# Delta-rule attention, expert mixture, linear recurrence and gated feed-forward stack

A Trainium2 kernel in raw Bass, and a series of changes to it. Each change is traced through the code, then its result is given.

The kernel takes four sequences of 1024 tokens in `NT` = 8 tiles of `W` = 512 columns. In a lead-in of `LEAD` = 5 tiles, queries, keys and values are projected, normalised and packed, while the first 12 of 19 weight pieces pass through the two buffers `ws0` and `ws1` and are split into high and low F32R parts. `schedule` then interleaves the last three preparations (`ramps`) with `dense` and `tails` stages, first unrolled and then in a `Fori` loop. Each engine runs its own instruction stream, and cumulative semaphore counts order them; the names in `START` carry a credit of one. Many SBUF tensors overlay one another, and the eight PSUM banks are shared between stages, so the same counts also say when a buffer or bank is free.

## The inputs

The reference program's inputs, by name, type and shape:

~~~text
L0_attn_hidden_states: float32 [4, 1024, 128]
L0_attn_Wq: float32 [128, 128]
L0_attn_Wk: float32 [128, 128]
L0_attn_Wv: float32 [128, 128]
L0_attn_conv_q: float32 [128, 4]
L0_attn_conv_k: float32 [128, 4]
L0_attn_conv_v: float32 [128, 4]
L0_attn_Wb: float32 [4, 128]
L0_attn_Wmix: float32 [4, 128]
L0_attn_norm_w: float32 [32]
L0_attn_Wo: float32 [128, 128]
L0_ffn_router_w: float32 [8, 128]
L0_ffn_w1: float32 [8, 256, 128]
L0_ffn_w2: float32 [8, 128, 256]
L1_attn_a_param: float32 [128]
L1_attn_w_in: float32 [8, 16, 16]
L1_attn_w_a: float32 [8, 16, 16]
L1_ffn_w1_w: float32 [512, 128]
L1_ffn_w1_s: float32 [512]
L1_ffn_w2_w: float32 [512, 128]
L1_ffn_w2_s: float32 [512]
L1_ffn_h1_w: float32 [512, 512]
L1_ffn_h1_s: float32 [512]
L1_ffn_h2_w: float32 [512, 512]
L1_ffn_h2_s: float32 [512]
L1_ffn_w3_w: float32 [128, 512]
L1_ffn_w3_s: float32 [128]
~~~

## The kernel

This version passes the check below. Parts that the changes do not touch are left out, as marked.

~~~python
from contextlib import ExitStack
import numpy as np
import concourse.bass as bass
import concourse.mybir as mybir
from concourse.alu_op_type import AluOpType as ALU
F32 = mybir.dt.float32
F32R = mybir.dt.float32r
U32 = mybir.dt.uint32
ACT = mybir.ActivationFunctionType
AX = mybir.AxisListType
B, L, D = 4, 1024, 128
NH, DK, C = 4, 32, 32
TOK = 128
NT = L // TOK
W = B * TOK
CN = TOK // C
CT = B * CN
NC = NT * CT
TAPS = 4
HALO = TAPS - 1
E, HID = 8, 256
HC = HID // 128
FF = 512
FC = FF // 128
LN_EPS, RMS_EPS, L2_EPS = 1e-5, 1e-5, 1e-6
WF = 2 * FF + 2 * FC * FF + FC * 128
WM = 2 * E * HID
PIECE = 512
NPIECE = (WM + WF) // PIECE
PIECES = ((0, 1), (2, 3), (4, 5), (6, 7, 8), (9, 10, 11), (12,), (13, 14, 15), (16, 17, 18))
PIECE_BUF = tuple(p % 2 for p in range(NPIECE))
LEAD = 5
SK, SQ, SV, SATT, SKT, SVT = range(6)
NPACK = 6
C_ID, C_MEAN, C_HEAD, C_CAUSAL, C_EYE, C_SEL = 0, 128, 256, 384, 416, 448
N_CONST = C_SEL + E
V_S1, V_S2, V_HS1, V_HS2, V_S3, V_NORM, V_AP = 0, 4, 8, 12, 16, 17, 18
V_EPS, V_L2E, N_VEC = 19, 20, 21
def build(nc, io):
    ctx = ExitStack()
    with ctx:
        top = [(nc.sbuf_base + 63) // 64 * 64]
        def cols(shape):
            n = 4
            for d in shape[1:]:
                n *= d
            return (n + 31) // 32 * 32
        def over(name, shape, dt, at):
            return nc.alloc_sbuf_tensor_at(name, shape, dt, offset=at)
        def sb(name, shape, dt=F32):
            at = top[0]
            top[0] += cols(shape)
            return over(name, shape, dt, at)
        def ps(name):
            return ctx.enter_context(nc.psum_tensor(name, [128, 512], F32))
        def sem(name):
            return ctx.enter_context(nc.semaphore(name))
# ... lines 58 to 87 left out
        f1, f2, f3 = (sb(n, [128, W]) for n in ("f1", "f2", "f3"))
        pk = sb("pk", [128, CT, NPACK, C])
        xt = sb("xt", [128, B, TOK + HALO])
        xv = xt[:, :, HALO:HALO + TOK]
        at_xth = top[0]
        xth = sb("xth", [128, B, TOK + HALO], F32R); xtl = sb("xtl", [128, B, TOK + HALO], F32R)
        at_xs = top[0]
        xs = sb("xs", [128, B, TOK + HALO])
        ws = [sb("ws0", [128, PIECE])]
        tb = sb("tb", [128, B, CN, C])
        texp = sb("texp", [128, 2, B, NH, C])
        spread = sb("spread", [128, 8, NH, C])
        sexp = sb("sexp", [128, B, NH, DK])
        qpc = sb("qpc", [128, B, 2, C])
        tmp = sb("tmp", [128, 256])
        at_fa = top[0]
        fah = sb("fah", [128, FC, W], F32R); fal = sb("fal", [128, FC, W], F32R)
        at_fb = top[0]
        fbh = sb("fbh", [128, FC, W], F32R); fbl = sb("fbl", [128, FC, W], F32R)
        wmh = sb("wmh", [128, WM], F32R); wml = sb("wml", [128, WM], F32R)
        wfh = sb("wfh", [128, WF], F32R);
        at_wfl = top[0]
        wfl = sb("wfl", [128, WF], F32R)
        assert top[0] <= nc.sbuf_usable_end, top[0]
        wqkv = over("wqkv", [128, 3, 128], F32, temps)
        conv = over("conv", [128, 3, TAPS, 128], F32, temps + 2048)
        wtap = over("wtap", [128, 3, TAPS, 128], F32, at_x)
        wtaph = over("wtaph", [128, 3, TAPS, 128], F32R, at_f)
        wtapl = over("wtapl", [128, 3, TAPS, 128], F32R, at_x3)
        i1 = at_wfl
        kkp = over("kkp", [128, 2 * CT, C], F32, at_fa)
        apm02 = over("apm", [128, C, C], F32, at_fa + 4096)
        apms = [apm02, over("apm1", [128, C, C], F32, at_x), apm02, over("apm3", [128, C, C], F32, at_xth)]
        tpms = [over("tpm", [128, C, C], F32, at_fa + 8192), over("tpm3", [128, C, C], F32, at_xs)]
        ttps = [over("ttp", [128, 2 * CT, C], F32, at_fa + 12288), over("ttp3", [128, 2 * CT, C], F32, at_xth)]
        ws.append(over("ws1", [128, PIECE], F32, temps + 6144))
        bank = [ps(f"bank{i}") for i in range(8)]
        xsh = [xth, over("xth1", [128, B, TOK + HALO], F32R, temps)]
        xsl = [xtl, over("xtl1", [128, B, TOK + HALO], F32R, temps + 2112)]
        pk1, pk2 = (over(n, [128, CT, NPACK, C], F32, at) for n, at in (("pk1", i1), ("pk2", at_fb)))
        pks = [pk, pk1, pk2, pk1] + [pk2] * 4
        kq = [[a1[:, :], a2[:, :]], [over(n, [128, W], F32, at_fb + 12288 + 2048 * i)[:, :] for i, n in enumerate(("k1", "q1"))]]
        squ = [[a3[:, :], a4[:, :]], [hf[:, 0, :], hf[:, 1, :]]]
        btanh = [a5[:, :], yg[:, 0, :]]
        btran = [oT[:, :], yg[:, 1, :]]
        kspread = [[spread[:, :, :, :], texp[:, :, :, :, :].rearrange("p s b h c -> p (s b) h c")],
                   [gb[:, :, :].rearrange("p s (g h c) -> p (s g) h c", h=NH, c=C),
                    over("spread1", [128, 8, NH, C], F32, at_fb + 12288)[:, :, :, :]]]
        O_G, O_U, O_H1, O_H2, O_W3 = 0, FF, 2 * FF, 2 * FF + FC * FF, 2 * FF + 2 * FC * FF
        O_UP, O_DN = 0, E * HID
        NM = WM // PIECE
        def up_or_down(p):
            return (O_DN + p * PIECE) % WM
        def dense_part(p):
            return O_W3 if p == NM else 3072 + (p - NM - 1) * PIECE if p < NM + 5 else (p - NM - 5) * PIECE
        def buf_of(p):
            return ws[PIECE_BUF[p]]
        def loaded(p):
            return S[f"ws_in{PIECE_BUF[p]}"], 16 * (PIECE_BUF[:p].count(PIECE_BUF[p]) + 1)
        CENTRED = tuple(range((WM - O_DN) // PIECE)) + (NM,)
        def part_of(p, moe, ff):
            o = up_or_down(p) if p < NM else dense_part(p)
            return (moe if p < NM else ff)[:, o:o + PIECE]
        def high_of(p):
            return part_of(p, wmh, wfh)
        def low_of(p):
            return part_of(p, wml, wfl)
        names = """w_in cst_in conv_in x_in pk_stored pk_loaded tb_in fw_in ws_in0 ws_in1 ws_hi ws_lo xs_in tt_stored
            ws_sum ws_mean ws_cen s3_row s3_read cen_ready w3_scaled wo_sum wo_mean wo_cen
            wtap_f wtap_hi wtap_done xt_hi xt_ready
            beta_proj qkv_proj qkv_act sq_done ss_done rs_ln rs_act kq_done kt_done vt_done kexp_done gram_done
            bt_ready beta_tmp beta_tok_done gram_read
            inv_in tinit t_mul t_step t_turned t_ready s_zero sp_step
            texp_ready m2_done wu_ready m4_done qp_step os_done s_ready o_copied
            mixl_done mix_act mix_o o_ready osq_done oss_done ors_done og_done wo_done x1_hi
            r_done lg_ready tk1 tk2 tk3 tk4 tk5 th_done tk6 tk7 gate_ready gtp_done gt_hi gt_ready
            gbp_done gb_ready up_done gelu_done hi1 lo0 lo1 dn_done yg_ready acc_ready
            lru_proj lru_t lru_a lru_m lru_l lru_mult lru_gx lru_b lru_scan hst_ready x3_hi x3_ready
            g_done u_done g_act glu_f glu_hi fa_ready h1_done h1_act h1_hi fb_ready h2_done h2_act h2_hi f2_ready
            w3_done out_stored""".split()
        S = {n: sem(n) for n in names}
        for n in "1234":
            for k in ("d", "sq", "var", "rs", "x"):
                S[k + n] = sem(f"ln{n}_{k}")
        S["y3"], S["mu3"] = sem("ln3_y"), sem("ln3_mu")
        START = """m2_done wu_ready qp_step os_done s_ready o_copied x1 d2
            dn_done lo0 lo1 gelu_done yg_ready acc_ready gb_ready w3_done gt_ready rs3 d3 lg_ready mix_act
            hst_ready out_stored fa_ready h1_done h2_done fb_ready x4 o_ready rs4 d4 x3_ready
            g_act glu_f""".split()
        CREDIT = {n: 1 for n in START}
        def after(name, n):
            return S[name], n + CREDIT.get(name, 0)
        block = ctx.enter_context(nc.Block())
        V, A, P, G = nc.vector, nc.scalar, nc.tensor, nc.gpsimd
        def rep(ap, axis, n):
            shape = list(ap.shape)
            shape[axis] = n
            return ap.broadcast_to(shape)
        def heads(n):
            return rep(cst[:, C_HEAD:C_HEAD + 128].rearrange("p (o h c) -> p o h c", o=1, h=NH), 1, n)
        def f32(ap):
            return ap.bitcast(F32)
        def by_seq(ap):
            return ap.rearrange("p (b n) -> p b n", b=B)
        LN_EXP = "natural_log_exp_and_others"
        def by_chunk(ap):
            return ap.rearrange("p (c i) -> p c i", c=CT)
        def need(eng, name, n):
            if n > 0:
                eng.wait_ge(S[name], n)
        def slot(t):
            return 1 if t % 2 == 0 or t >= LEAD else 0
        def x_slot(t):
            return 1 if t % 2 == 0 and t < LEAD else 0
        def last_in(which, t):
            return max([p for p in range(t) if which(p) == which(t)], default=-1)
        def steps(half):
            return range(0, 16) if half == 0 else range(16, C - 1)
        def pack_slot(t):
            return 0 if t == 0 else 1 if t in (1, 3) else 2
        def schedule(eng, ramps, dense, tails):
            ramps[0](0, LEAD)
            ramps[1](0, LEAD + 1)
            dense(0, 1, None)
            ramps[2](0, 1, LEAD + 2)
            dense(1, 2, None, 1)
            tails(0, 1, 2, None, 2)
            dense(2, 3, 0, 3)
            tails(1, 2, 3, 0, 4)
            dense(3, 4, 1, 5)
            with eng.Fori(3, NT - 2) as t:
                tails(t - 1, t, t + 1, t - 2)
                dense(t + 1, t + 2, t - 1)
# ... lines 221 to 228 left out
        def _(sp):
            def load_x(t):
                sp.dma_start(xt[:, :, :], io["xh"][:, bass.ds(t * B, B), :]).then_inc(S["x_in"], 16)
            def load_tb(t):
                sp.dma_start(tb[:, :, :, :].rearrange("p b n c -> p (b n) c"),
                             io["tt"][:, bass.ds(t * CT, CT), :]).then_inc(S["tb_in"], 16)
            def load_tile(t):
                sp.wait_ge(*after("o_ready", t))
                sp.dma_start(pk[:, :, 1:, :], io["pack"][:, bass.ds(t * CT, CT), :, :]).then_inc(S["pk_loaded"], 16)
                load_tb(t)
                sp.wait_ge(S["wo_done"], t)
                load_x(t)
            def store_out(t):
                sp.wait_ge(*after("x4", t + 1))
                sp.dma_start(io["out"][:, bass.ds(t * W, W)], f1[:, :]).then_inc(S["out_stored"], 16)
            def load_xs(t):
                need(sp, "beta_proj", t)
                need(sp, "xt_ready", t)
                sp.dma_start(xs[:, :, :], io["xh"][:, t * B:(t + 1) * B, :]).then_inc(S["xs_in"], 16)
            def load_piece(p):
                need(sp, "ws_lo", max([q + 1 for q in range(p) if PIECE_BUF[q] == PIECE_BUF[p]], default=0))
# ... lines 250 to 252 left out
            def store_pack(t):
# ... lines 254 to 256 left out
                need(sp, "pk_stored", 16 * (t - 1))
                sp.dma_start(io["pack"][:, t * CT:(t + 1) * CT, :, :], pks[t][:, :, 1:, :]).then_inc(S["pk_stored"], 16)
            def store_tt(p):
                need(sp, "t_ready", p + 1)
                need(sp, "tt_stored", 16 * p)
                sp.dma_start(io["tt"][:, 2 * p * CT:2 * (p + 1) * CT, :], ttps[p // 3][:, :, :]).then_inc(S["tt_stored"], 16)
            sp.dma_start(wqkv[:, :, :], io["wqkv"]).then_inc(S["conv_in"], 16)
            sp.dma_start(conv[:, :, :, :], io["conv"]).then_inc(S["conv_in"], 16)
            load_xs(0)
            sp.dma_start(wsm[:, :, :], io["wsm"]).then_inc(S["w_in"], 16)
            sp.dma_start(vec[:, :], io["vec"]).then_inc(S["w_in"], 16)
            sp.dma_start(cst[:, :], io["cst"]).then_inc(S["cst_in"], 16)
            sp.dma_start(wr[:, :], io["wr"]).then_inc(S["fw_in"], 16)
            sp.dma_start(iota[:, :], io["iota"]).then_inc(S["fw_in"], 16)
            for p in PIECES[0]:
                load_piece(p)
# ... lines 273 to 284 left out
            def load_next(t):
                sp.wait_ge(S["tt_stored"], 16 * t)
                sp.wait_ge(S["pk_stored"], 16 * t)
                load_tile(t)
            def ramp1(a, s):
# ... lines 290 to 293 left out
            def ramp2(a, s):
                for p in PIECES[s][:2]:
                    load_piece(p)
                load_xs(s + 1)
                load_next(a + 1)
                store_tt(1)
                for p in PIECES[s][2:] + PIECES[s + 1][:2]:
                    load_piece(p)
                store_pack(s)
            def ramp3(m, a, s):
                load_next(a + 1)
                store_pack(s)
            def dense(m, a, f, inv=0):
                if isinstance(m, int) and m == 0:
                    load_piece(PIECES[NT - 1][2])
                if inv == 1:
                    store_tt(2)
                if inv == 5:
                    store_tt(3)
                    sp.wait_ge(S["tt_stored"], 64)
            def tails(f, m, a, l, inv=0):
                if a is not None and (not isinstance(a, int) or a < NT - 1):
                    if isinstance(a, int) and a == 3:
                        sp.wait_ge(S["tt_stored"], 48)
                    load_tile(a + 1)
                if l is not None:
# ... lines 320 to 323 left out
        def _(pe):
            def mm(out, lhsT, rhs, start=True, stop=True, skip=False):
                return P.matmul(out, lhsT, rhs, start=start, stop=stop, skip_group_check=skip)
# ... lines 327 to 330 left out
            def flat(ap):
                return ap.rearrange("p h c -> p (h c)")
            def beta(t):
                pe.wait_ge(S["xs_in"], 16 * t + 16)
                if t < LEAD:
                    need(pe, "bt_ready", t)
                    bk = 3
                else:
                    need(pe, "gram_read", 2 * t)
                    if t == NT - 1:
                        pe.wait_ge(*after("gb_ready", E))
                    bk = 7
                mm(by_seq(bank[bk][:, :]), wsm[:, 0, :], xs[:, :, HALO:HALO + TOK]).then_inc(S["beta_proj"], 1)
            def project(t, m):
                pe.wait_ge(S["xt_ready"], t + 1)
                if t < LEAD:
                    need(pe, "qkv_act", 3 * (t - 1) + m + 1)
                elif m < 2:
                    need(pe, "rs_ln", 2 * (t - 1) + m + 1)
                    if t == NT - 1:
                        pe.wait_ge(*after("gelu_done", 3 * E))
                else:
                    need(pe, "gram_read", 2 * (t - 1) + 1)
                    if t == NT - 1:
                        pe.wait_ge(*after("yg_ready", E))
                o = m if t < LEAD else 4 + m
                xh, xl = xsh[x_slot(t)], xsl[x_slot(t)]
                for k in range(TAPS):
                    i = mm3(by_seq(bank[o][:, :]), wtaph[:, m, k, :], wtapl[:, m, k, :],
                            xh[:, :, k:k + TOK], xl[:, :, k:k + TOK], start=k == 0, stop=k == TAPS - 1)
                i.then_inc(S["qkv_proj"], 1)
            def squares(t):
                for m in range(2):
                    pe.wait_ge(S["sq_done"], 2 * t + m + 1)
                    need(pe, "rs_ln", 2 * (t - 1) + m + 1)
                    mm(bank[4 + m][:, :], head_w, squ[slot(t)][m]).then_inc(S["ss_done"], 1)
            def gram(t, g):
                pe.wait_ge(S["kq_done"], 2 * t + 2)
                pe.wait_ge(S["kexp_done"], 2 * t + g + 1)
                need(pe, "gram_read", 2 * (t - 1) + g + 1)
                if t >= LEAD:
                    pe.wait_ge(*((S["bt_ready"], t + 1) if g else (S["qkv_act"], 3 * t + 3)))
                for c in range(8):
                    i = mm(bank[6 + g][:, c * 64:(c + 1) * 64], flat(kspread[slot(t)][g][:, c, :, :]),
                           flat(pks[t][:, g * 8 + c, SK:SQ + 1, :]))
                i.then_inc(S["gram_done"], 1)
            pe.wait_ge(S["w_in"], 32)
            pe.wait_ge(S["wtap_done"], 1)
            beta(0)
            for m in range(3):
                project(0, m)
            pe.wait_ge(S["cst_in"], 16)
            mm(bank[6][:, 0:D], vec[:, V_S3:V_S3 + 1].broadcast_to([128, 128]), ident).then_inc(S["s3_row"], 1)
            pe.wait_ge(S["s3_read"], 1)
# ... lines 385 to 392 left out
            pe.wait_ge(S["s_zero"], 1)
            pe.wait_ge(S["fw_in"], 32)
            pe.wait_ge(S["qkv_act"], 3 * LEAD)
            pe.wait_ge(S["bt_ready"], LEAD)
            def mean_product(n, t, src, bk):
                pe.wait_ge(S["y" + n], t + 1)
                mm(bank[bk][:, :], mean_w, src[:, :]).then_inc(S["mu" + n], 1)
            def var_product(n, t, src, bk):
                pe.wait_ge(S["sq" + n], t + 1)
                mm(bank[bk][:, :], mean_w, src[:, :]).then_inc(S["var" + n], 1)
            def delta_wu(t, n):
                pe.wait_ge(S["texp_ready"], CN * t + n + 1)
                pe.wait_ge(S["pk_loaded"], 16 * t)
                pe.wait_ge(*after("wu_ready", CN * t + n))
                for b in range(B):
                    i = mm(bank[0][:, b * 64:(b + 1) * 64], flat(texp[:, n % 2, b, :, :]),
                           flat(pk[:, b * CN + n, SKT:SVT + 1, :]))
                i.then_inc(S["m2_done"], 1)
# ... lines 411 to 422 left out
            def delta_state(t, n):
                k = CN * t + n
                pe.wait_ge(*after("qp_step", 2 * k + 2))
                pe.wait_ge(*after("s_ready", k))
                for b in range(B):
                    i = mm(bank[2][:, b * 64:(b + 1) * 64], flat(sexp[:, b, :, :]),
                           flat(qpc[:, b, :, :]), start=False, stop=b == B - 1, skip=True)
                i.then_inc(S["os_done"], 1)
            def up(t, e):
                pe.wait_ge(*after("x1", t + 1))
                for c in range(HC):
                    pe.wait_ge(*after("gelu_done", 3 * (E * t + e) - 1 + c if e else 3 * E * t))
                    o = O_UP + e * HID + c * 128
                    mm3(bank[4 + c][:, :], wmh[:, o:o + 128], wml[:, o:o + 128], x1h[:, :], x1l[:, :])\
                        .then_inc(S["up_done"], 1)
            def gate_rows(t, e):
                pe.wait_ge(*after("gt_ready", t + 1))
                pe.wait_ge(*after("gb_ready", E * t + e))
                mm(bank[7][:, :], sel[:, e:e + 1].broadcast_to([128, 128]), gtT[:, :]).then_inc(S["gbp_done"], 1)
# ... lines 442 to 451 left out
            def mix_gate(a):
                pe.wait_ge(S["x_in"], 16 * a + 16)
                mm(by_seq(bank[3][:, :]), wsm[:, 1, :], xv).then_inc(S["mixl_done"], 1)
            def head_sums(a):
                pe.wait_ge(S["osq_done"], a + 1)
                pe.wait_ge(*after("o_copied", CN * a + CN))
                mm(bank[2][:, :], head_w, a2[:, :]).then_inc(S["oss_done"], 1)
            def attention_out(a):
                pe.wait_ge(S["og_done"], a + 1)
                mm(by_seq(bank[3][:, :]), centre_w[:, :], xv, stop=False)
                mm(bank[3][:, :], wsm[:, 2, :], a3[:, :], start=False).then_inc(S["wo_done"], 1)
            def attention_var(a):
                pe.wait_ge(S["ors_done"], 2 * a + 2)
                var_product("1", a, a2, 2)
# ... lines 466 to 469 left out
            def router(a):
                pe.wait_ge(*after("x1", a + 1))
                for b in range(B):
                    i = mm(bank[2][:, b * E:(b + 1) * E], x1[:, b * TOK:(b + 1) * TOK], wr[:, :])
                i.then_inc(S["r_done"], 1)
# ... lines 475 to 479 left out
            def ramp1(a, s):
# ... lines 481 to 483 left out
                project(s, 1)
                delta_attn(a, 0)
                delta_state(a, 0)
                delta_wu(a, 1)
                project(s, 2)
                delta_attn(a, 1)
                delta_state(a, 1)
                delta_wu(a, 2)
                squares(s)
                delta_attn(a, 2)
                delta_state(a, 2)
                delta_wu(a, 3)
                gram(s, 0)
                mix_gate(a)
                delta_attn(a, 3)
                delta_state(a, 3)
                gram(s, 1)
                project(s + 1, 0)
                project(s + 1, 1)
            def ramp2(a, s):
                pe.wait_ge(S["wo_cen"], 1)
                pe.wait_ge(S["cen_ready"], 1)
                head_sums(a)
                squares(s)
                beta(s)
                attention_out(a)
                attention_var(a)
                project(s, 2)
                gram(s, 0)
                router(a)
                gram(s, 1)
                gate_turn(a)
            def ramp3(m, a, s):
                head_sums(a)
                var_product("2", m, m2, 1)
                project(s, 0)
                project(s, 1)
                attention_out(a)
                lru_gates(m)
                squares(s)
                attention_var(a)
                project(s, 2)
                beta(s)
                router(a)
                pe.wait_ge(S["lru_t"], 2 * m + 2)
                mean_product("3", m, m1, 0)
                gram(s, 0)
                gram(s, 1)
                gate_turn(a)
                var_product("3", m, m2, 1)
                pe.wait_ge(*after("d3", m + 1))
                pe.wait_ge(*after("rs3", 2 * m + 1))
            def dense(m, a, f, inv=0):
                if a is not None:
                    pe.wait_ge(*after("lg_ready", a))
                    delta_wu(a, 0)
                if isinstance(m, int) and m in (0, 1):
                    pe.wait_ge(S["ws_lo"], WM // PIECE)
                    pe.wait_ge(S["rs_ln"], 2 * (LEAD + 2 + m))
                    pe.wait_ge(S["gram_read"], 2 * (LEAD + 2 + m))
                for e in range(E):
                    if m is not None:
                        up(m, e)
                        gate_rows(m, e)
                    if e == 0 and f is not None:
                        output_product(f)
                    if a is not None:
                        (delta_state if e % 2 else delta_attn)(a, e // 2)
                    if a is not None and e == 4:
                        mix_gate(a)
                    if m is not None and e:
                        if f is not None and e == 1:
                            pe.wait_ge(*after("d4", f + 1))
                        down(m, e - 1)
                    if a is not None and e % 2 and e < E - 1:
                        delta_wu(a, e // 2 + 1)
                    if f is not None and e == E - 1:
                        if a is not None:
                            pe.wait_ge(*after("mix_act", a + 1))
                        var_product("4", f, f2, 3)
                if m is not None:
                    down(m, E - 1)
            def output_product(f):
                for c in range(FC):
                    pe.wait_ge(S["f2_ready"], FC * f + c + 1)
                    w = O_W3 + c * 128
                    i = mm3(bank[6][:, :], wfh[:, w:w + 128], wfl[:, w:w + 128], fah[:, c, :], fal[:, c, :],
                            start=c == 0, stop=c == FC - 1)
                i.then_inc(S["w3_done"], 1)
# ... lines 573 to 590 left out
            def tails(f, m, a, l, inv=0):
                if f is not None:
                    last = f + 2 if m is not None else NT
                    if isinstance(f, int) and f == 0:
                        pe.wait_ge(S["ws_lo"], NPIECE)
                    pe.wait_ge(*after("x3_ready", f + 1))
                    pe.wait_ge(*after("gelu_done", 3 * E * last))
# ... lines 598 to 647 left out
        def _(act):
# ... lines 649 to 652 left out
            def heads_in(t, m):
                s, p = slot(t), last_in(slot, t)
                act.wait_ge(S["qkv_proj"], 3 * t + m + 1)
                bk = bank[m if t < LEAD else 4 + m]
                if t == NT - 1 and m == 0:
                    act.wait_ge(*after("dn_done", E))
                    act.wait_ge(*after("yg_ready", E))
                if m < 2:
                    need(act, "kq_done", 2 * p + 2)
                    need(act, "gram_done", 2 * p + 2)
                    A.activation(kq[s][m], bk[:, :], ACT.Silu).then_inc(S["qkv_act"], 1)
                    act.wait_ge(S["qkv_act"], 3 * t + m + 1)
                    A.activation(squ[s][m], kq[s][m], ACT.Square).then_inc(S["sq_done"], 1)
                else:
                    need(act, "pk_stored", 16 * last_in(pack_slot, t))
                    A.activation(pks[t][:, :, SV, :], by_chunk(bk[:, :]), ACT.Silu).then_inc(S["qkv_act"], 1)
            def beta_in(t):
                act.wait_ge(S["beta_proj"], t + 1)
                need(act, "beta_tmp", last_in(slot, t) + 1)
                if t == NT - 1:
                    act.wait_ge(*after("d2", 1))
                A.activation(btanh[slot(t)], bank[3 if t < LEAD else 7][:, :], ACT.Tanh, scale=0.5).then_inc(S["bt_ready"], 1)
            def norms_ln(t):
                s = slot(t)
                for m in range(2):
                    act.wait_ge(S["ss_done"], 2 * t + m + 1)
                    A.activation(squ[s][m], bank[4 + m][:, :], ACT.Ln, bias=l2e).then_inc(S["rs_ln"], 1)
            def norms_exp(t):
                s = slot(t)
                for m in range(2):
                    act.wait_ge(S["rs_ln"], 2 * t + m + 1)
                    A.activation(squ[s][m], squ[s][m], ACT.Exp, scale=-0.5).then_inc(S["rs_act"], 1)
            def key_spread(t, g):
                s, p = slot(t), last_in(slot, t)
                act.wait_ge(S["kq_done"], 2 * t + 1 + g)
                need(act, "gram_done", 2 * p + g + 1)
                for h in range(NH):
                    i = A.activation(kspread[s][g][:, :, h, :], pks[t][:, g * 8:(g + 1) * 8, SK, :], ACT.Copy,
                                     scale=head_w[:, h * DK:h * DK + 1])
                i.then_inc(S["kexp_done"], 1)
            act.wait_ge(S["w_in"], 32)
            for t in range(LEAD):
                for m in range(3):
# ... lines 696 to 705 left out
            def square(n, t, src, dst):
                act.wait_ge(*after("d" + n, t + 1))
                A.activation(dst[:, :], src[:, :], ACT.Square).then_inc(S["sq" + n], 1)
            def rstd_ln(n, t, bk, dst):
                act.wait_ge(S["var" + n], t + 1)
                A.activation(dst[:, :], bank[bk][:, :], ACT.Ln, bias=eps).then_inc(S["rs" + n], 1)
            def rstd_exp(n, t, dst):
                act.wait_ge(*after("rs" + n, 2 * t + 1) if n in "34" else (S["rs" + n], 2 * t + 1))
                A.activation(dst[:, :], dst[:, :], ACT.Exp, scale=-0.5).then_inc(S["rs" + n], 1)
            def mix_tanh(a):
# ... lines 716 to 718 left out
            def head_squares(a):
                act.wait_ge(*after("o_ready", a + 1))
                A.activation(a2[:, :], a1[:, :], ACT.Square).then_inc(S["osq_done"], 1)
# ... lines 722 to 761 left out
            def ramp2(a, s):
                head_squares(a)
                heads_in(s, 1)
                A.preload_act_table_set(LN_EXP)
                head_ln(a)
                norms_ln(s)
                head_exp(a)
                norms_exp(s)
                key_spread(s, 0)
                attention_square(a)
                rstd_ln("1", a, 2, a4)
                rstd_exp("1", a, a4)
                key_spread(s, 1)
                heads_in(s, 2)
                beta_in(s)
                gate_tanh(a)
# ... lines 778 to 851 left out
            def tails(f, m, a, l, inv=0):
                F_, M_, A_, L_ = f is not None, m is not None, a is not None, l is not None
# ... lines 854 to 962 left out
            def ramp2(a, s):
                solve_init(2)
                solve(2, range(8))
                t_spread(a + 1, 0)
                t_spread(a + 1, 1)
                solve(2, range(8, 24))
            def ramp3(m, a, s):
                t_spread(a + 1, 0)
                t_spread(a + 1, 1)
# ... lines 972 to 1023 left out
        def _(dve):
            tt, ts, stt = V.tensor_tensor, V.tensor_scalar, V.scalar_tensor_tensor
            dve.wait_ge(S["conv_in"], 32)
            tt(wtap[:, :, :, :], rep(wqkv[:, :, :].rearrange("p m (o n) -> p m o n", o=1), 2, TAPS),
               conv[:, :, :, :], ALU.mult).then_inc(S["wtap_f"], 1)
            dve.wait_ge(S["wtap_hi"], 1)
            tt(wtapl[:, :, :, :], wtap[:, :, :, :], f32(wtaph[:, :, :, :]), ALU.subtract).then_inc(S["wtap_done"], 1)
            def split_x(t):
                x = x_slot(t)
                dve.wait_ge(S["xs_in"], 16 * t + 16)
                need(dve, "qkv_proj", 3 * last_in(x_slot, t) + 3)
                V.tensor_copy(xsh[x][:, :, :], xs[:, :, :]).then_inc(S["xt_hi"], 1)
                dve.wait_ge(S["xt_hi"], t + 1)
                tt(xsl[x][:, :, :], xs[:, :, :], f32(xsh[x][:, :, :]), ALU.subtract).then_inc(S["xt_ready"], 1)
            def unit_rows(t):
                s = slot(t)
                pack = pks[t]
                need(dve, "pk_stored", 16 * last_in(pack_slot, t))
                for m in range(2):
                    dve.wait_ge(S["rs_act"], 2 * t + m + 1)
                    tt(pack[:, :, SK + m, :], by_chunk(kq[s][m]), by_chunk(squ[s][m]), ALU.mult).then_inc(S["kq_done"], 1)
                dve.wait_ge(S["kq_done"], 2 * t + 1)
                V.transpose(pack[:, :, SKT, :], pack[:, :, SK, :]).then_inc(S["kt_done"], 1)
            def value_rows(t):
                pack = pks[t]
                dve.wait_ge(S["qkv_act"], 3 * t + 3)
                V.transpose(pack[:, :, SVT, :], pack[:, :, SV, :]).then_inc(S["vt_done"], 1)
            def beta_rows(t):
                s = slot(t)
                dve.wait_ge(S["bt_ready"], t + 1)
                V.transpose(btran[s], btanh[s]).then_inc(S["beta_tmp"], 1)
                dve.wait_ge(S["beta_tmp"], t + 1)
                ts(beta_tok[:, t * CT:(t + 1) * CT], btran[s][:, 0:W:C], 0.5, 0.5, ALU.mult, ALU.add)\
                    .then_inc(S["beta_tok_done"], 1)
            def gram_rows(t, g):
                pack = pks[t]
                bk = bank[6 + g][:, :].rearrange("p (c s i) -> p c s i", c=8, s=2)
                dve.wait_ge(S["gram_done"], 2 * t + g + 1)
                dve.wait_ge(S["beta_tok_done"], t + 1)
                need(dve, "inv_in", t // 2)
                c0 = t % 2 * CT + g * 8
                tt(pack[:, g * 8:(g + 1) * 8, SATT, :], bk[:, :, 1, :],
                   rep(causal.rearrange("p (o i) -> p o i", o=1), 1, 8), ALU.mult)
                tt(kkp[:, c0:c0 + 8, :], bk[:, :, 0, :],
                   rep(beta_tok[:, t * CT + g * 8:t * CT + g * 8 + 8].rearrange("p (c o) -> p c o", o=1), 2, C),
                   ALU.mult).then_inc(S["gram_read"], 1)
            def solve_in(p):
                dve.wait_ge(S["gram_read"], 4 * p + 4)
                if p == 2:
                    dve.wait_ge(S["t_turned"], 1)
                V.transpose(apms[p][:, :, :], kkp[:, :, :].rearrange("p c j -> p j c")).then_inc(S["inv_in"], 1)
            def solve_out(p):
                ttp = ttps[p // 3]
                dve.wait_ge(S["t_step"], (C - 1) * (p + 1))
                if p:
                    dve.wait_ge(S["tt_stored"], 16 * p)
                    dve.wait_ge(S["texp_ready"], CN)
                V.transpose(ttp[:, :, :].rearrange("p c i -> p i c"), tpms[p // 3][:, :, :]).then_inc(S["t_turned"], 1)
                dve.wait_ge(S["t_turned"], p + 1)
                tt(ttp[:, :, :], ttp[:, :, :],
                   rep(beta_tok[:, 2 * p * CT:2 * (p + 1) * CT].rearrange("p (c o) -> p c o", o=1), 2, C), ALU.mult)\
                    .then_inc(S["t_ready"], 1)
            def centre_rows(w, total, name, count):
                V.tensor_reduce(total, w, AX.X, ALU.add).then_inc(S[name + "_sum"], 1)
                dve.wait_ge(S[name + "_sum"], count)
                ts(total, total, -1.0 / D, None, ALU.mult).then_inc(S[name + "_mean"], 1)
                dve.wait_ge(S[name + "_mean"], count)
                tt(w, w, rep(total.rearrange("p (g o) -> p g o", o=1), 2, D), ALU.add).then_inc(S[name + "_cen"], 1)
            def split_pieces(pieces):
                for p in pieces:
                    dve.wait_ge(*loaded(p))
                    if p in CENTRED:
                        w = buf_of(p)[:, :].rearrange("p (g o) -> p g o", o=D)
                        if p == NM:
                            tt(w, w, rep(s3row[:, :].rearrange("p (g o) -> p g o", g=1), 1, FC), ALU.mult)\
                                .then_inc(S["w3_scaled"], 1)
                            dve.wait_ge(S["w3_scaled"], 1)
                        i = CENTRED.index(p)
                        centre_rows(w, wsum[:, 4 * i:4 * i + 4], "ws", i + 1)
                        dve.wait_ge(S["ws_cen"], i + 1)
                    V.tensor_copy(high_of(p), buf_of(p)[:, :]).then_inc(S["ws_hi"], 1)
                    dve.wait_ge(S["ws_hi"], p + 1)
                    tt(low_of(p), buf_of(p)[:, :], f32(high_of(p)), ALU.subtract).then_inc(S["ws_lo"], 1)
            n_sp = [0]
            ap = vec[:, V_AP:V_AP + 1]
# ... lines 1109 to 1113 left out
            def softplus_log():
                n_sp[0] = 2
                dve.wait_ge(S["sp_step"], 2)
                sp_op(ts(col(2), col(1), 2.0, None, ALU.add))
                sp_op(V.reciprocal(col(3), col(2)))
                sp_op(tt(col(4), col(1), col(3), ALU.mult))
                sp_op(tt(col(5), col(4), col(4), ALU.mult))
                sp_op(ts(col(6), col(5), 1.0 / 17, 1.0 / 15, ALU.mult, ALU.add))
                for k in (13, 11, 9, 7, 5, 3, 1):
                    sp_op(tt(col(7), col(6), col(5), ALU.mult))
                    sp_op(ts(col(6), col(7), 1.0 / k, None, ALU.add))
                sp_op(tt(col(7), col(6), col(4), ALU.mult))
                sp_op(ts(col(8), ap, 0.0, None, ALU.max))
                sp_op(stt(col(9), col(7), 2.0, col(8), ALU.mult, ALU.add))
                sp_op(ts(col(10), col(9), -4.0, None, ALU.mult))
                sp_op(ts(col(11), col(9), -8.0, None, ALU.mult))
            split_x(0)
            dve.wait_ge(S["w_in"], 32)
            stt(col(0), ap, -1.0, ap, ALU.mult, ALU.max).then_inc(S["sp_step"], 1)
            dve.wait_ge(S["cst_in"], 16)
            V.tensor_copy(sel[:, :], cst[:, C_SEL:C_SEL + E])
            tt(centre_w[:, :], ident, mean_w, ALU.subtract).then_inc(S["cen_ready"], 1)
            V.memset(f32(gtT[:, :]), 0.0)
            V.memset(sexp[:, :, :, :], 0.0)
            V.memset(hst[:, :], 0.0).then_inc(S["s_zero"], 1)
            dve.wait_ge(S["s3_row"], 1)
            V.tensor_copy(s3row[:, :], bank[6][:, 0:D]).then_inc(S["s3_read"], 1)
            split_x(1)
            centre_rows(wsm[:, 2:3, :], wsum[:, 20:21], "wo", 1)
            for t in range(LEAD):
                unit_rows(t)
                value_rows(t)
                if t + 2 <= LEAD:
                    split_x(t + 2)
                beta_rows(t)
                split_pieces(PIECES[t][:2])
                if t == 1:
                    softplus_log()
                gram_rows(t, 0)
                gram_rows(t, 1)
                split_pieces(PIECES[t][2:])
                if t in (1, 3):
                    solve_in(t // 2)
            solve_out(0)
            def centre(n, t, buf, bk):
                dve.wait_ge(S["mu" + n], t + 1)
                tt(buf[:, :], buf[:, :], bank[bk][:, :], ALU.subtract).then_inc(S["d" + n], 1)
            def scale(n, t, buf, rs, out):
                dve.wait_ge(*after("rs" + n, 2 * t + 2) if n in "34" else (S["rs" + n], 2 * t + 2))
                return tt(out[:, :], buf[:, :], rs[:, :], ALU.mult)
            def delta_spread(t, n):
                k = CN * t + n
                dve.wait_ge(*after("m2_done", k + 1))
                dve.wait_ge(*after("os_done", k))
                tt(spread[:, :, :, :], rep(bank[0][:, 0:256].rearrange("p (s o c) -> p s o c", s=8, o=1), 2, NH),
                   heads(8), ALU.mult).then_inc(S["wu_ready"], 1)
            def delta_qp(t, n):
                k = CN * t + n
                dve.wait_ge(S["m4_done"], k + 1)
                bk = bank[1][:, 0:256].rearrange("p (b s c) -> p b s c", b=B, s=2)
                tt(qpc[:, :, 0, :], pk[:, n:CT:CN, SQ, :], bk[:, :, 0, :], ALU.subtract).then_inc(S["qp_step"], 1)
# ... lines 1175 to 1262 left out
            def gate_rows(a):
                dve.wait_ge(S["gtp_done"], a + 1)
                V.tensor_copy(gtT[0:E, :], bank[3][0:E, :]).then_inc(S["gt_hi"], 1)
                dve.wait_ge(S["gt_hi"], a + 1)
                tt(gtT[32:32 + E, :], bank[3][0:E, :], f32(gtT[0:E, :]), ALU.subtract).then_inc(S["gt_ready"], 1)
# ... lines 1268 to 1288 left out
            def ramp2(a, s):
                solve_out(1)
                solve_in(2)
                head_scale(a)
                unit_rows(s)
                split_pieces(PIECES[s][:2])
                attention_norm(a)
                split_pieces(PIECES[s][2:])
                split_x(s + 1)
                top_two(a)
                gate_weights(a)
                value_rows(s)
                beta_rows(s)
                gram_rows(s, 0)
                gate_rows(a)
                gram_rows(s, 1)
# ... lines 1305 to 1365 left out
            def tails(f, m, a, l, inv=0):
                F_, M_, A_, L_ = f is not None, m is not None, a is not None, l is not None
# ... lines 1368 to 1423 left out
def _layout(a):
    f = lambda n: np.asarray(a[n], dtype=np.float32)
    T = lambda m: np.ascontiguousarray(m.T)
# ... lines 1427 to 1457 left out
    vec[:, V_NORM] = np.tile(f("L0_attn_norm_w"), NH)
# ... lines 1459 to 1469 left out
def program(nc, ins):
    io = {n: nc.dram_tensor(f"in_{n}", v.shape, F32, kind="ExternalInput").ap() for n, v in ins.items()}
    io["out"] = nc.dram_tensor("out_0", (128, NT * W), F32, kind="ExternalOutput").ap()
    io["pack"] = nc.dram_tensor("pack", (128, NC, NPACK - 1, C), F32, kind="Internal").ap()
    io["tt"] = nc.dram_tensor("tt", (128, NC, C), F32, kind="Internal").ap()
    build(nc, io)
# ... lines 1476 to 1485 left out
~~~

## The check

Each version is built for the chip and then run in the instruction-level simulator with its race detector on. The run must end, and the outputs must be finite and agree with the reference within bounds. A version can fail by a data race (a PSUM bank conflict among them), a semaphore race, a deadlock, NaN or inf, wrong values, a read of memory that it has not written, or a refusal by the build. The simulator fills memory that was never written with NaN and refuses most reads of bytes that still belong to an earlier tile.

## Change 1, to the kernel above

~~~diff
--- before.py
+++ after.py
@@ -1146,7 +1146,7 @@
                 if t + 2 <= LEAD:
                     split_x(t + 2)
                 beta_rows(t)
-                split_pieces(PIECES[t][:2])
+                split_pieces(PIECES[t])
                 if t == 1:
                     softplus_log()
                 gram_rows(t, 0)
~~~

The first `split_pieces` call in the `LEAD` loop now takes all of `PIECES[t]` before `gram_rows`, while the later call on `PIECES[t][2:]` stays. Two things are to be checked: whether each piece is scaled, centred and split once, so that `ws_hi` and `ws_lo` keep step with `p + 1`, and whether `sp` can load every third piece without waiting on that tile's `gram_rows`.

`PIECES[3]` is `(6, 7, 8)`. `split_pieces(PIECES[t])` now splits all three ahead of `gram_rows(3, 0)`, and the unchanged `split_pieces(PIECES[t][2:])` names piece 8 again. `NM` is 4096 / 512 = 8, so piece 8 takes the `p == NM` branch: a multiply into `ws0` raises `w3_scaled`, and `dve.wait_ge(S["w3_scaled"], 1)` guards the `tensor_reduce` of those bytes. The first pass leaves the count at 1, so in the second pass the wait is met before the new multiply finishes. The Trainium skill's VectorE page says the DRAIN between two Vector instructions does not make a read after a write safe. The reduce reads `ws0` unordered with the multiply, which is a data race.

The second pass would also lift `ws_lo` to 10 with piece 9 unsplit, opening `ws1` to `load_piece(11)` too early. That takes the pass's last subtract, several instructions after the reduce.

On `sp`, `load_piece(8)` needs `ws_lo` 7, raised by piece 6 in the same call. That wait counts no `gram_rows`.

Verdict: it fails with a data race.

Result: the version failed with a data race.

~~~text
RaceCondition: Single-core race (core 0)
READ(ws0_98) without proper synchronization with prior op WRITE(ws0_98) which is DVE instruction #124, but this READ is only synchronized with DVE instructions through #118.
Prior Instruction I-6655 : DVE TensorTensor wait:S[ws_in0]>=80 out=[dt.float32@ws0_98_set:[[512, 128], [1, 512]]] in=[dt.float32@ws0_98_set:[[512, 128], [1, 512]], dt.float32@s3row_53_set:[[128, 128], [0, 4], [1, 128]]] op=AluOpType.mult  update:S[w3_scaled]++1
Current Instruction I-6657 : DVE TensorReduce wait:S[w3_scaled]>=1 out=[dt.float32@wsum_54_set+16:[[24, 128], [1, 4]]] in=[dt.float32@ws0_98_set:[[512, 128], [128, 4], [1, 128]]] op=AluOpType.add axis=AxisListType.X  update:S[ws_sum]++1
~~~

## Change 2, to the kernel above

This one passes the check and is taken as given; later changes start from it.

~~~diff
--- before.py
+++ after.py
@@ -1142,6 +1142,9 @@
             centre_rows(wsm[:, 2:3, :], wsum[:, 20:21], "wo", 1)
             for t in range(LEAD):
                 unit_rows(t)
+                if t == LEAD - 1:
+                    split_pieces(PIECES[t - 1][2:])
+                    solve_in(1)
                 value_rows(t)
                 if t + 2 <= LEAD:
                     split_x(t + 2)
@@ -1151,9 +1154,10 @@
                     softplus_log()
                 gram_rows(t, 0)
                 gram_rows(t, 1)
-                split_pieces(PIECES[t][2:])
-                if t in (1, 3):
-                    solve_in(t // 2)
+                if t < LEAD - 2 or t == LEAD - 1:
+                    split_pieces(PIECES[t][2:])
+                if t == 1:
+                    solve_in(0)
             solve_out(0)
             def centre(n, t, buf, bk):
                 dve.wait_ge(S["mu" + n], t + 1)
~~~

## Change 3, on top of change 2

~~~diff
--- before.py
+++ after.py
@@ -499,16 +499,16 @@
                 delta_state(a, 3)
                 gram(s, 1)
                 project(s + 1, 0)
+                beta(s + 1)
                 project(s + 1, 1)
             def ramp2(a, s):
                 pe.wait_ge(S["wo_cen"], 1)
                 pe.wait_ge(S["cen_ready"], 1)
                 head_sums(a)
                 squares(s)
-                beta(s)
+                project(s, 2)
                 attention_out(a)
                 attention_var(a)
-                project(s, 2)
                 gram(s, 0)
                 router(a)
                 gram(s, 1)
@@ -536,14 +536,18 @@
             def dense(m, a, f, inv=0):
                 if a is not None:
                     pe.wait_ge(*after("lg_ready", a))
+                    if isinstance(m, int) and m == 0:
+                        pe.wait_ge(S["qkv_act"], 3 * (LEAD + 2))
+                        pe.wait_ge(S["bt_ready"], LEAD + 2)
                     delta_wu(a, 0)
                 if isinstance(m, int) and m in (0, 1):
                     pe.wait_ge(S["ws_lo"], WM // PIECE)
                     pe.wait_ge(S["rs_ln"], 2 * (LEAD + 2 + m))
-                    pe.wait_ge(S["gram_read"], 2 * (LEAD + 2 + m))
                 for e in range(E):
                     if m is not None:
                         up(m, e)
+                        if isinstance(m, int) and m in (0, 1) and e == 0:
+                            pe.wait_ge(S["gram_read"], 2 * (LEAD + 2 + m))
                         gate_rows(m, e)
                     if e == 0 and f is not None:
                         output_product(f)
~~~

On the tensor engine `beta(s + 1)` moves into `ramp1`, `project(s, 2)` moves ahead of `attention_out`, and `dense` waits for `gram_read` only after the first `up`. Two things are to be checked: whether `gram_read` can reach `beta(s + 1)`'s count before `project(s + 1, 1)` is issued, and whether all that `up(m, 0)` and `delta_wu(a, 0)` overwrite is free without the earlier `gram_read` wait.

`ramp1` runs as `ramps[0](0, LEAD)`, so the moved call is `beta(6)`. Its `xs_in` 112 was already awaited by `split_x(6)`, whose `xt_ready` 7 `project(6, 0)` takes. Its `gram_read` 12 is `gram_rows(5, 1)`, which waits for `gram_done` 12 from `gram(5, 1)`, two calls earlier on the tensor queue; for `beta_tok_done` 6, which follows the `bt_ready` 6 that `gram(5, 1)` awaits; and for `inv_in` 2 from `solve_in(1)`. `project(6, 1)` is read by `heads_in(s, 1)` in the next ramp, so the count needs nothing from it. `project(6, 2)` needs `gram_read` 11, which that 12 covers, and bank 6 then stays with it until the `qkv_act` 21 that `gram(6, 0)` awaits. Bank 7 stays with `beta(6)` until `bt_ready` 7, which `gram(6, 1)` awaits.

`delta_wu(a, 0)` stood above the removed wait already. It writes bank 0 under its own `wu_ready` count, and `ramp3` closes on `d3` for the mean kept there. Its added waits, `qkv_act` 21 and `bt_ready` 7, repeat those of `gram(6, 0)` and `gram(6, 1)`. `up(m, 0)` writes banks 4 and 5, which `rs_ln` 14 or 16 frees from `squares`. Gram results lie in banks 6 and 7, and `gate_rows`, which writes bank 7, still follows `gram_read`.

Verdict: it passes the check.

Result: the version passed the check.

## Change 4, on top of change 2

~~~diff
--- before.py
+++ after.py
@@ -30,6 +30,7 @@
 PIECES = ((0, 1), (2, 3), (4, 5), (6, 7, 8), (9, 10, 11), (12,), (13, 14, 15), (16, 17, 18))
 PIECE_BUF = tuple(p % 2 for p in range(NPIECE))
 LEAD = 5
+SP_STEPS = 26
 SK, SQ, SV, SATT, SKT, SVT = range(6)
 NPACK = 6
 C_ID, C_MEAN, C_HEAD, C_CAUSAL, C_EYE, C_SEL = 0, 128, 256, 384, 416, 448
@@ -103,7 +104,7 @@
         at_fa = top[0]
         fah = sb("fah", [128, FC, W], F32R); fal = sb("fal", [128, FC, W], F32R)
         at_fb = top[0]
-        fbh = sb("fbh", [128, FC, W], F32R); fbl = sb("fbl", [128, FC, W], F32R)
+        fbl = sb("fbl", [128, FC, W], F32R); fbh = sb("fbh", [128, FC, W], F32R)
         wmh = sb("wmh", [128, WM], F32R); wml = sb("wml", [128, WM], F32R)
         wfh = sb("wfh", [128, WF], F32R);
         at_wfl = top[0]
@@ -117,7 +118,7 @@
         i1 = at_wfl
         kkp = over("kkp", [128, 2 * CT, C], F32, at_fa)
         apm02 = over("apm", [128, C, C], F32, at_fa + 4096)
-        apms = [apm02, over("apm1", [128, C, C], F32, at_x), apm02, over("apm3", [128, C, C], F32, at_xth)]
+        apms = [apm02, over("apm1", [128, C, C], F32, at_wfl - 4 * WF + 8192), apm02, over("apm3", [128, C, C], F32, at_xth)]
         tpms = [over("tpm", [128, C, C], F32, at_fa + 8192), over("tpm3", [128, C, C], F32, at_xs)]
         ttps = [over("ttp", [128, 2 * CT, C], F32, at_fa + 12288), over("ttp3", [128, 2 * CT, C], F32, at_xth)]
         ws.append(over("ws1", [128, PIECE], F32, temps + 6144))
@@ -152,10 +153,10 @@
             return part_of(p, wmh, wfh)
         def low_of(p):
             return part_of(p, wml, wfl)
-        names = """w_in cst_in conv_in x_in pk_stored pk_loaded tb_in fw_in ws_in0 ws_in1 ws_hi ws_lo xs_in tt_stored
+        names = """w_in cst_in conv_in x_in pk_half pk_stored pk_loaded tb_in fw_in ws_in0 ws_in1 ws_hi ws_lo xs_in tt_stored
             ws_sum ws_mean ws_cen s3_row s3_read cen_ready w3_scaled wo_sum wo_mean wo_cen
             wtap_f wtap_hi wtap_done xt_hi xt_ready
-            beta_proj qkv_proj qkv_act sq_done ss_done rs_ln rs_act kq_done kt_done vt_done kexp_done gram_done
+            beta_proj qkv_proj qkv_act sq_done ss_done rs_ln rs_act kq_done kt_done vt_done kexp_done kexp_pool gram_done
             bt_ready beta_tmp beta_tok_done gram_read
             inv_in tinit t_mul t_step t_turned t_ready s_zero sp_step
             texp_ready m2_done wu_ready m4_done qp_step os_done s_ready o_copied
@@ -189,7 +190,7 @@
             return ap.bitcast(F32)
         def by_seq(ap):
             return ap.rearrange("p (b n) -> p b n", b=B)
-        LN_EXP = "natural_log_exp_and_others"
+        LN_EXP, LN, SILU = "natural_log_exp_and_others", "natural_log", "silu_and_others"
         def by_chunk(ap):
             return ap.rearrange("p (c i) -> p c i", c=CT)
         def need(eng, name, n):
~~~

The change swaps the allocation order of `fbh` and `fbl`, moves `apm1` from `at_x` into `wfh`, and adds one constant, two semaphores and two table-set names. Two things are to be checked: whether `fbl` and `fbh` are written only after the earlier accesses to `pk2`, `k1`, `q1` and `spread1`, and whether `apm1` is dead before `split_pieces` writes those columns of `wfh`.

`fbl` and `fbh` take 8192 bytes each from `at_fb`. `pk2` fills bytes 0 to 12287, and `k1`, `q1` and `spread1` lie in 12288 to 16383. In the version it starts from, `fbh` covers `pk2` up to 8191 and `fbl` the rest, so both are already held behind a store of `pk2`, one DMA over all chunks: tile 6's (`pk_stored` 96) in `dense(0, 1, None)` and tile 7's (`pk_stored` 112) in `dense(1, 2, None, 1)`. New is `fbh` over the upper three. `unit_rows(7)` reads `k1` and `q1` for `kq_done` 16, which `gram(7, 1)` awaits before it reads `spread1`. `gram_rows(7, 1)` follows on `gram_done` 16 and writes `SATT` of `pk2` chunks 8 to 15, which tile 7's store reads. Writes of `fbh` held behind a tile's store are behind that tile's upper readers.

`at_wfl - 4 * WF` is the start of `wfh`, so `apm1` takes columns 2048 to 3071. By `dense_part` only pieces 17 and 18 write there. Their loads wait for `ws_lo` 16 and 17, which places them after piece 15, split in `ramp2`. That `ramp2` opens with `solve_out(1)`, which waits for `t_step` 62, two solves of 31 steps. `apm1` is dead by then.

Verdict: it passes the check.

Result: the version passed the check.
